# A change to a kernel

A Trainium2 kernel in Tile for eight cores. Each change is traced through the code before it is run; then its result is given, and at the end why.

## The inputs

From the reference program:

~~~python
kernel_name = 'mk_xattn_ffn_d1_seqx_r4_c6ec25'
~~~

The reference program's inputs, by name, type and shape, before any split over the cores:

~~~text
x: bfloat16 [16, 128, 256]
ctx_1024: bfloat16 [16, 128, 256]
L0_xattn_wqg: bfloat16 [256]
L0_xattn_bqg: bfloat16 [256]
L0_xattn_wkg: bfloat16 [256]
L0_xattn_bkg: bfloat16 [256]
L0_xattn_wvg: bfloat16 [256]
L0_xattn_bvg: bfloat16 [256]
L0_xattn_wql: bfloat16 [256]
L0_xattn_bql: bfloat16 [256]
L0_xattn_wkl: bfloat16 [256]
L0_xattn_bkl: bfloat16 [256]
L0_xattn_wvl: bfloat16 [256]
L0_xattn_bvl: bfloat16 [256]
L0_xattn_wp: bfloat16 [256]
L0_xattn_bp: bfloat16 [256]
L0_ffn_gate_w: bfloat16 [256, 8]
L0_ffn_w1: bfloat16 [8, 256, 1024]
L0_ffn_b1: bfloat16 [8, 1024]
L0_ffn_w2: bfloat16 [8, 1024, 256]
L0_ffn_b2: bfloat16 [8, 256]
~~~

## The kernel

This version passes the check below.

~~~python
from contextlib import ExitStack
import concourse.bass as bass
import concourse.tile as tile
from concourse import mybir
from concourse.libnrt import PhysicalAddress, get_dma_mask_from_physical, logical_to_physical_core_id
BF = mybir.dt.bfloat16
F16 = mybir.dt.float16
F32 = mybir.dt.float32
I32 = mybir.dt.int32
ALU = mybir.AluOpType
ACTF = mybir.ActivationFunctionType
AX = mybir.AxisListType
ET = mybir.EngineType
def input_shard_spec():
    ax = ("core_a", "core_b", "hbm")
    return {
        "x": (ax, None, None),
        "ctx_1024": (ax, None, None),
        "L0_ffn_w1": (None, None, "hbm"),
        "L0_ffn_b1": (None, "hbm"),
        "L0_ffn_w2": (None, "hbm", None),
    }
def kernel(tc, ins, outs):
    nc = tc.nc
    P = 128
    NW = (5, 2, 6, 8, 6, 10)
    x, ctx, out = ins["x"], ins["ctx_1024"], outs[0]
    L = lambda n: ins["L0_xattn_" + n]
    row = lambda ap: ap[:].unsqueeze(0)
    V, A, G, T, S = nc.vector, nc.scalar, nc.gpsimd, nc.tensor, nc.sync
    with (
        tc.sbuf_pool(name="const", bufs=1) as cp,
        tc.sbuf_pool(name="wk", bufs=1) as wp,
        tc.sbuf_pool(name="wgt", bufs=1) as wg,
        tc.sbuf_pool(name="hp", bufs=2) as hp,
        tc.psum_pool(name="po_", bufs=2) as pp,
        tc.manual_schedule(engines={ET.PE, ET.Activation, ET.DVE, ET.Pool, ET.SP}),
        ExitStack() as late,
    ):
        early = ExitStack()
        pa = early.enter_context(tc.psum_pool(name="pa", bufs=3))
        ph = early.enter_context(tc.psum_pool(name="ph", bufs=3))
        def bank(shape, dt, name, pool=None):
            pool = pool or pa
            return pool.tile(shape, dt, name=name, tag="bank")
        xs = wp.tile([P, 2, 256], BF, name="xs")
        cs = wp.tile([P, 2, 256], BF, name="cs")
        wq = cp.tile([P, 2, 256], BF, name="wq")
        krow = cp.tile([P, 2, 2, 256], BF, name="krow")
        brow = cp.tile([P, 2, 256], BF, name="brow")
        vv = cp.tile([5, 256], BF, name="vv")
        wpr = cp.tile([1, 256], BF, name="wpr")
        gw = cp.tile([P, 2, 8], BF, name="gw")
        b1r = cp.tile([P, 128], BF, name="b1r")
        b2r = cp.tile([P, 256], BF, name="b2r")
        w1t = [wg.tile([P, 2, 512], BF, name=f"w1_{e}") for e in range(8)]
        w2t = [wg.tile([P, 4, 256], BF, name=f"w2_{e}") for e in range(8)]
        def load_w(i):
            e = i // 2
            if i % 2 == 0:
                S.dma_start(out=w1t[e][:], in_=ins["L0_ffn_w1"][e, :, :].rearrange("(k p) f -> p k f", p=P))
            else:
                S.dma_start(out=w2t[e][:], in_=ins["L0_ffn_w2"][e, :, :].rearrange("(t p) d -> p t d", p=P))
        vrow = lambda i: vv[i:i + 1, :]
        A.preload_act_table_set("natural_log_exp_and_others")
        S.dma_start(out=xs[:], in_=x[:, :, :].rearrange("b n c -> n b c"))
        A.dma_start(out=cs[:], in_=ctx[:, :, :].rearrange("b n c -> n b c"))
        bro = lambda n: row(L(n)).to_broadcast([P, 256])
        S.dma_start(out=krow[:, 0, 0, :], in_=bro("wkg"))
        A.dma_start(out=wq[:, 0, :], in_=bro("wqg"))
        S.dma_start(out=krow[:, 0, 1, :], in_=bro("wkl"))
        A.dma_start(out=wq[:, 1, :], in_=bro("wql"))
        S.dma_start(out=gw[:], in_=ins["L0_ffn_gate_w"][:, :].rearrange("(k p) e -> p k e", p=P))
        S.dma_start(out=wpr[:], in_=row(L("wp")))
        S.dma_start(out=vrow(0), in_=row(L("bp")))
        ident = cp.tile([P, P], BF, name="ident")
        V.memset(ident[:], 0.0)
        V.memset(b1r[:], 0.0)
        V.memset(b2r[:], 0.0)
        G.affine_select(out=ident[:], in_=ident[:], compare_op=ALU.not_equal, fill=1.0, base=0, pattern=[[-1, P]], channel_multiplier=1)
        for i, n in ((0, "bqg"), (1, "bql")):
            G.dma_start(out=brow[:, i, :], in_=bro(n))
        for i, n in ((0, "bkg"), (1, "bkl")):
            G.dma_start(out=krow[:, 1, i, :], in_=bro(n))
        for i, n in ((2, "wvl"), (4, "bvl")):
            G.dma_start(out=vrow(i), in_=row(L(n)))
        load_w(0)
        for i, n in ((1, "wvg"), (3, "bvg")):
            S.dma_start(out=vrow(i), in_=row(L(n)))
        for i in range(1, 3):
            load_w(i)
        S.dma_start(out=b1r[0:32, :], in_=ins["L0_ffn_b1"][:, :].rearrange("e (t f) -> (e t) f", f=128))
        load_w(3)
        load_w(4)
        S.dma_start(out=b2r[0:8, :], in_=ins["L0_ffn_b2"][:, :])
        for i in range(5, 10):
            load_w(i)
        tri = cp.tile([P, P], BF, name="tri")
        ones = cp.tile([P, P], BF, name="ones")
        tie = cp.tile([1, 2, 8], BF, name="tie")
        epsc = cp.tile([P, 1], F32, name="epsc")
        aTb = [wp.tile([P, 4, P], BF, name=f"aTb{b}") for b in range(2)]
        V.memset(ones[:], 1.0)
        step1 = cp.tile([P, 18], F32, name="step1")
        mskp = cp.tile([P, 2, 9], BF, name="mskp")
        msk = mskp[:, :, 0:8]
        V.memset(mskp[:], 0.0)
        V.memset(step1[:], 1.0)
        V.memset(step1[:, 8:9], 0.0)
        mcs = cp.tile([P, 19], BF, name="mcs")
        V.memset(mcs[:, 0:1], 0.0)
        V.memset(epsc[:], 1e-5)
        ci = wp.tile([1, 19], I32, name="ci")
        for i, c in enumerate((1, 2, 256)):
            V.memset(ci[0:1, i:i + 1], c)
        least = cp.tile([1, 2, 8], F32, name="least")
        V.memset(least[0:1, 0, :], 1.0)
        V.memset(least[0:1, 1, :], 0.0)
        cx = wp.tile([1, 16], I32, name="cx")
        gz = cp.tile([P, 2, 2, 2, 8], BF, name="gz")
        V.memset(gz[:], 0.0)
        for b in range(2):
            V.memset(aTb[b][:], 0.0)
        ctp = bank([P, 2, 2, 128], BF, "ctp")
        xtp = bank([P, 2, 2, 128], BF, "xtp")
        warm = [bank([P, 4, 128], F32, "warm0")]
        def keep_warm(n, wide=False):
            for _ in range(n):
                if wide:
                    T.matmul(warm[-1][:], lhsT=ones[:], rhs=ones[:].unsqueeze(1).to_broadcast([P, 4, 128]), start=True, stop=True)
                else:
                    T.matmul(warm[-1][:, 0, :], lhsT=ones[:], rhs=ones[:], start=True, stop=True)
        keep_warm(NW[0], True)
        yT = wp.tile([P, 2, 768], BF, name="yT")
        yP = wp.tile([P, 2, 768], BF, name="yP")
        yr = wp.tile([P, 2, 512], BF, name="yr")
        xo = wp.tile([P, 2, 768], BF, name="xo")
        xr = wp.tile([P, 2, 768], BF, name="xr")
        yl = [wp.tile([P, 2, 256], BF, name=f"yl{i}") for i in range(7)]
        y7 = wp.tile([P, 2, 768], BF, name="y7")
        for t in yl[0:4]:
            V.memset(t[:], 0.0)
        for t in yl[4:6]:
            A.copy(out=t[:], in_=aTb[0][:].rearrange("p (k a) n -> p k (a n)", k=2))
        st = wp.tile([P, 2, 6], F32, name="st")
        mv = wp.tile([P, 2, 2], F32, name="mv")
        rs = wp.tile([P, 2], F32, name="rs")
        q0 = wp.tile([P, 2, 256], BF, name="q0")
        qq = wp.tile([P, 2, 2, 256], BF, name="qq")
        kk = [wp.tile([P, 2, 256], BF, name=f"kk{b}") for b in range(2)]
        gmean = cp.tile([P, 8], F32, name="gmean")
        gwc = cp.tile([P, 2, 8], F32, name="gwc")
        wp2 = cp.tile([P, 2], F32, name="wp2")
        xT = wp.tile([P, 2, 2, 128], BF, name="xT")
        cT = wp.tile([P, 2, 2, 128], BF, name="cT")
        colp = bank([P, 12], F32, "colp", ph)
        for b in range(2):
            V.bn_stats(out=st[:, b, :], in_=xs[:, b, :])
            V.bn_aggr(out=mv[:, b, :], in_=st[:, b, :])
            A.activation(out=rs[:, b:b + 1], in_=mv[:, b, 1:2], func=ACTF.Ln, bias=epsc[:], scale=1.0)
            A.activation(out=rs[:, b:b + 1], in_=rs[:, b:b + 1], func=ACTF.Exp, scale=-0.5)
        def mk_kk(eng, b, g):
            eng.tensor_tensor(out=kk[b][:, g, :], in0=cs[:, b, :], in1=krow[:, 0, g, :], op=ALU.mult)
        def mk_q0(b):
            V.tensor_scalar(out=q0[:, b, :], in0=xs[:, b, :], scalar1=mv[:, b, 0:1], scalar2=rs[:, b:b + 1], op0=ALU.subtract, op1=ALU.mult)
        def mk_qq(b, g):
            V.tensor_tensor(out=qq[:, b, g, :], in0=q0[:, b, :], in1=wq[:, g, :], op=ALU.mult)
        mk_kk(G, 1, 0)
        mk_kk(V, 0, 0)
        mk_q0(0)
        mk_kk(V, 0, 1)
        mk_qq(0, 0)
        mk_qq(0, 1)
        mk_q0(1)
        mk_kk(V, 1, 1)
        mk_qq(1, 0)
        for h in range(2):
            for b in range(2):
                T.transpose(ctp[:, h, b, :], cs[:, b, h * 128:(h + 1) * 128], ident[:])
        for h in range(2):
            for b in range(2):
                T.transpose(xtp[:, h, b, :], xs[:, b, h * 128:(h + 1) * 128], ident[:])
        A.copy(out=cT[:], in_=ctp[:])
        A.copy(out=xT[:], in_=xtp[:])
        scs = [bank([P, 4, 64], F32, f"sc{b}", ph) for b in range(2)]
        begun = {}
        def sc_mm(b, bq, bk, gs=(0, 1), stop=False):
            for g in gs:
                for p in range(2):
                    for u in range(2):
                        c = p * 128 + u * 64
                        lt = brow[:, g, c:c + 64] if bq else qq[:, b, g, c:c + 64]
                        rt = krow[:, 1, g, c:c + 64] if bk else kk[b][:, g, c:c + 64]
                        T.matmul(scs[b][u * 64:(u + 1) * 64, g * 2 + p, :], lhsT=lt, rhs=rt, start=(b, u) not in begun, stop=(stop and g == 1 and p == 1), skip_group_check=True)
                        begun[b, u] = True
        mxs = [wp.tile([P, 2, 4], F32, name=f"mx{b}") for b in range(2)]
        def row_max(b):
            V.tensor_reduce(out=mxs[b][:, 0, :], in_=scs[b][:], axis=AX.X, op=ALU.max)
        def neg_max(b):
            V.tensor_scalar(out=mxs[b][:, 1, :], in0=mxs[b][:, 0, :], scalar1=-1.0 / 16.0, scalar2=None, op0=ALU.mult)
        a, c = (0,), (1,)
        keep_warm(NW[1])
        sc_mm(0, True, False)
        sc_mm(0, True, True, a)
        sc_mm(0, False, False, a)
        sc_mm(0, False, True, a)
        sc_mm(0, False, False, c)
        sc_mm(0, True, True, c)
        sc_mm(0, False, True, c, stop=True)
        row_max(0)
        mk_qq(1, 1)
        sc_mm(1, True, True)
        for h in range(2):
            T.matmul(colp[:, 8 + h:9 + h], lhsT=wpr[0:1, h * 128:(h + 1) * 128], rhs=ones[0:1, 0:1], start=True, stop=True)
        for k in range(2):
            T.matmul(colp[:, 0:8], lhsT=ones[:], rhs=gw[:, k, :], start=(k == 0), stop=(k == 1))
        sc_mm(1, True, False)
        for g in range(2):
            sc_mm(1, False, True, (g,))
            sc_mm(1, False, False, (g,), stop=True)
        colb = bank([P, 2, 6], BF, "colb", pp)
        b1c = cp.tile([P, 32], F32, name="b1c")
        for h in range(2):
            T.transpose(colb[:, h, 0:5], vv[:, h * 128:(h + 1) * 128], ident[0:5, 0:5])
        keep_warm(NW[2])
        neg_max(0)
        V.tensor_scalar(out=gmean[:], in0=colp[:, 0:8], scalar1=1.0 / 256.0, scalar2=None, op0=ALU.mult)
        V.tensor_scalar(out=wp2[:], in0=colp[:, 8:10], scalar1=2.0, scalar2=None, op0=ALU.mult)
        V.tensor_tensor(out=gwc[:], in0=gw[:], in1=gmean[:].unsqueeze(1).to_broadcast([P, 2, 8]), op=ALU.subtract)
        tiei = cp.tile([1, 2, 8], F32, name="tiei")
        G.iota(tiei[:], pattern=[[0, 2], [1, 8]], base=0, channel_multiplier=0, allow_small_or_imprecise_dtypes=True)
        G.tensor_scalar(out=tie[:], in0=tiei[:], scalar1=-1e-30, scalar2=None, op0=ALU.mult)
        gh = cp.tile([P, 2, 2, 8], BF, name="gh")
        gwp = cp.tile([P, 2, 8], F32, name="gwp")
        gph = cp.tile([P, 2, 2, 8], BF, name="gph")
        G.tensor_copy(out=gh[:, 0, :, :], in_=gwc[:])
        G.tensor_tensor(out=gh[:, 1, :, :], in0=gwc[:], in1=gh[:, 0, :, :], op=ALU.subtract)
        G.tensor_tensor(out=gwp[:], in0=gwc[:], in1=wp2[:].unsqueeze(2).to_broadcast([P, 2, 8]), op=ALU.mult)
        G.tensor_copy(out=gph[:, 0, :, :], in_=gwp[:])
        G.tensor_tensor(out=gph[:, 1, :, :], in0=gwp[:], in1=gph[:, 0, :, :], op=ALU.subtract)
        for u in range(2):
            G.tensor_copy(out=gz[u * 64:(u + 1) * 64, u, :, :, :], in_=gph[u * 64:(u + 1) * 64, :, :, :])
        w64 = cp.tile([P, 2, 2, 64], BF, name="w64")
        for p in range(2):
            V.tensor_scalar(out=w64[:, :, p, :], in0=ident[:].rearrange("k (u d) -> k u d", u=2), scalar1=wp2[:, p:p + 1], scalar2=None, op0=ALU.mult)
        vT = {(g, h): wp.tile([P, 2, 128], BF, name=f"vT{g}{h}") for g in range(2) for h in range(2)}
        exs = [wp.tile([P, 4, 64], F32, name=f"ex{b}") for b in range(2)]
        sms = [wp.tile([P, 4], F32, name=f"sm{b}") for b in range(2)]
        ats = [wp.tile([P, 4, 64], BF, name=f"at{b}") for b in range(2)]
        rcs = [wp.tile([P, 4], F32, name=f"r{b}") for b in range(2)]
        vcol = cp.tile([P, 2, 6], F32, name="vcol")
        bpc = cp.tile([P, 2], BF, name="bpc")
        def recip(b, js):
            V.reciprocal(out=rcs[b][:, js], in_=sms[b][:, js])
        def norm_a(b, js):
            V.tensor_tensor(out=ats[b][:, js, :], in0=exs[b][:, js, :], in1=rcs[b][:, js].unsqueeze(2).to_broadcast([P, 2, 64]), op=ALU.mult)
        ja, jb = slice(0, 2), slice(2, 4)
        def mk_vT(eng, g, h):
            eng.tensor_scalar(out=vT[g, h][:], in0=cT[:, h, :, :], scalar1=vcol[:, h, 1 + g:2 + g], scalar2=vcol[:, h, 3 + g:4 + g], op0=ALU.mult, op1=ALU.add)
        for j in range(4):
            A.activation(out=exs[0][:, j, :], in_=scs[0][:, j, :], func=ACTF.Exp, scale=1.0 / 16.0, bias=mxs[0][:, 1, j:j + 1], accum_out=sms[0][:, j:j + 1])
        row_max(1)
        V.tensor_copy(out=vcol[:, :, 0:5], in_=colb[:, :, 0:5])
        V.tensor_copy(out=bpc[:], in_=colb[:, :, 0])
        neg_max(1)
        for j in range(4):
            A.activation(out=exs[1][:, j, :], in_=scs[1][:, j, :], func=ACTF.Exp, scale=1.0 / 16.0, bias=mxs[1][:, 1, j:j + 1], accum_out=sms[1][:, j:j + 1])
        recip(0, ja)
        mk_vT(V, 0, 0)
        norm_a(0, ja)
        recip(0, jb)
        mk_vT(V, 1, 1)
        norm_a(0, jb)
        recip(1, ja)
        norm_a(1, ja)
        recip(1, jb)
        norm_a(1, jb)
        mk_vT(G, 0, 1)
        mk_vT(G, 1, 0)
        iotap1 = cp.tile([P, 512], F16, name="iotap1")
        G.affine_select(out=tri[:], in_=ones[:], compare_op=ALU.is_ge, fill=0.0, base=0, pattern=[[1, P]], channel_multiplier=-1)
        G.iota(iotap1[:], pattern=[[1, 512]], base=1, channel_multiplier=0, allow_small_or_imprecise_dtypes=True)
        for t in (xo, xr):
            G.memset(t[:, :, 512:768], 0.0)
        zps = bank([P, 2, 8], F32, "zps", ph)
        def z_pre():
            T.matmul(zps[:], lhsT=ones[0:1, :], rhs=tie[:], start=True, stop=False, skip_group_check=True)
            for b in range(2):
                for p in range(2):
                    for l in range(2):
                        T.matmul(zps[:, b, :], lhsT=xT[:, p, b, :], rhs=gh[:, l, p, :], start=False, stop=False, skip_group_check=True)
            for p in range(2):
                for l in range(2):
                    T.matmul(zps[:], lhsT=bpc[:, p:p + 1].to_broadcast([P, P]), rhs=gh[:, l, p, :].unsqueeze(1).to_broadcast([P, 2, 8]), start=False, stop=False, skip_group_check=True)
        pos = []
        def po_pre(b):
            po = bank([P, 256], F32, f"po{b}", pp)
            T.matmul(po[:], lhsT=ident[:], rhs=xs[:, b, :], start=True, stop=False, skip_group_check=True)
            T.matmul(po[:], lhsT=ones[0:1, :], rhs=vv[0:1, :], start=False, stop=False, skip_group_check=True)
            pos.append(po)
        po_pre(0)
        po_pre(1)
        z_pre()
        keep_warm(NW[3])
        wps, whi = [None] * 2, [None] * 2
        atps = [[None] * 2 for _ in range(2)]
        def w_mm(b):
            wps[b] = bank([P, 4, 2, 8], F32, f"wps{b}")
            for j in range(4):
                for u in range(2):
                    T.matmul(wps[b][u * 64:(u + 1) * 64, j, :, :], lhsT=ats[b][:, j, :], rhs=gz[:, u, :, j % 2, :], start=(j == 0), stop=(j == 3), skip_group_check=True)
        def tr_mm(b):
            atps[b] = [bank([P, 4, 64], F32, f"atp{b}{u}", (pa, ph)[b]) for u in range(2)]
            for j in range(4):
                for u in range(2):
                    sl = slice(u * 64, (u + 1) * 64)
                    T.matmul(atps[b][u][sl, j, :], lhsT=ats[b][:, j, :], rhs=w64[:, u, j % 2, :], start=True, stop=True)
        def a_ev(b):
            if b == 0:
                A.copy(out=aTb[b][0:64, :, 0:64], in_=atps[b][0][0:64, :, :])
            else:
                V.tensor_copy(out=aTb[b][0:64, :, 0:64], in_=atps[b][0][0:64, :, :])
            A.copy(out=aTb[b][64:128, :, 64:128], in_=atps[b][1][64:128, :, :])
        def w_ev(b):
            whi[b] = wp.tile([P, 4, 8], BF, name=f"whi{b}")
            with nc.allow_low_precision(reason="sum of two fp32, rounded once"):
                V.tensor_reduce(out=whi[b][:], in_=wps[b][:].rearrange("p j l e -> p j e l"), axis=AX.X, op=ALU.add)
        def z_mm(b):
            for j in range(4):
                g, p = j // 2, j % 2
                T.matmul(zps[:, b, :], lhsT=vT[g, p][:, b, :], rhs=whi[b][:, j, :], start=False, stop=(j == 3), skip_group_check=True)
        def po_mm(b):
            for p in range(2):
                for g in range(2):
                    T.matmul(pos[b][:, p * 128:(p + 1) * 128], lhsT=vT[g, p][:, b, :], rhs=aTb[b][:, g * 2 + p, :], start=False, stop=(p == 1 and g == 1), skip_group_check=True)
        m8 = wp.tile([P, 2, 8], F32, name="m8")
        st2 = wp.tile([P, 2, 6], F32, name="st2")
        mv2 = wp.tile([P, 2, 2], F32, name="mv2")
        rs2 = wp.tile([P, 2], F32, name="rs2")
        nmr = wp.tile([P, 2], F32, name="nmr")
        xn = wp.tile([P, 2, 256], BF, name="xn")
        tr_mm(0)
        w_mm(0)
        a_ev(0)
        w_ev(0)
        tr_mm(1)
        w_mm(1)
        po_mm(0)
        a_ev(1)
        w_ev(1)
        po_mm(1)
        z_mm(0)
        z_mm(1)
        cum = bank([P, 32], F32, "cum")
        gp = bank([P, 4, 8], F32, "gp")
        warm.append(bank([P, 4, 128], F32, "warm1"))
        groups = ((1,), (2, 3), (4,), (5,), (6,), (7,))
        slot = {r: (g, i) for g, rs_ in enumerate(groups) for i, r in enumerate(rs_)}
        mine = wp.tile([P, 2, 256], BF, name="mine")
        every = [wp.tile([P, len(rs_), 512], BF, name=f"every{g}") for g, rs_ in enumerate(groups)]
        with tc.collective(replica_groups=[list(range(8))], shared_outs=[xr[:], cx[:], yr[:]] + [t[:] for t in every], sems=3 + len(groups)) as cc:
            xsem, ysem, csem = cc.sems[0:3]
            def to_peer(sem, moves):
                for arm in tc.SwitchCoreId([ET.Pool], n=128):
                    me, peer = (logical_to_physical_core_id(arm.logical ^ i, arm.node_id_4, trn_type="TRN2") for i in (0, 1))
                    pa_ = PhysicalAddress.from_phys(peer, node_id=arm.node_id_4)
                    mask = get_dma_mask_from_physical(me, peer)
                    assert bin(mask).count("1") == 16
                    for dst, src in moves:
                        cc.remote_dma(dst, src, remote_sem=sem, pid=pa_.pnc, routing_id=pa_.rid, dma_engine_mask=mask)
            V.bn_stats(out=st2[:, 0, :], in_=pos[0][:])
            V.bn_aggr(out=mv2[:, 0, :], in_=st2[:, 0, :])
            T.matmul(cum[:], lhsT=b1r[0:32, :], rhs=ident[0:32, 0:32], start=True, stop=True)
            def rstd(b):
                A.activation(out=rs2[:, b:b + 1], in_=mv2[:, b, 1:2], func=ACTF.Ln, bias=epsc[:], scale=1.0)
                A.activation(out=rs2[:, b:b + 1], in_=rs2[:, b:b + 1], func=ACTF.Exp, scale=-0.5)
            rstd(0)
            for b in range(2):
                V.max(out=m8[:, b, :], in_=zps[:, b, :])
            for b in range(2):
                V.tensor_scalar(out=mskp[:, b, 0:8], in0=zps[:, b, :], scalar1=m8[:, b, 1:2], scalar2=None, op0=ALU.is_ge)
            V.tensor_tensor_scan(out=mcs[:, 1:19], data0=step1[:], data1=mskp[:].rearrange("p b e -> p (b e)"), initial=0.0, op0=ALU.mult, op1=ALU.add)
            def norm_x(b):
                V.scalar_tensor_tensor(out=nmr[:, b:b + 1], in0=mv2[:, b, 0:1], scalar=-1.0, in1=rs2[:, b:b + 1], op0=ALU.mult, op1=ALU.mult)
                A.activation(out=xn[:, b, :], in_=pos[b][:], func=ACTF.Identity, scale=rs2[:, b:b + 1], bias=nmr[:, b:b + 1])
            norm_x(0)
            A.copy(out=b1c[:], in_=cum[:])
            V.bn_stats(out=st2[:, 1, :], in_=pos[1][:])
            keep_warm(NW[4])
            for b in range(2):
                T.matmul(gp[:, 1 + b, :], lhsT=tri[:], rhs=mskp[:, b, 0:8], start=(b == 0), stop=False, skip_group_check=True)
            T.matmul(gp[:, 2, :], lhsT=ones[:], rhs=mskp[:, 0, 0:8], start=False, stop=False, skip_group_check=True)
            for b in range(2):
                T.matmul(gp[:, 1:4, :], lhsT=ones[:], rhs=mcs[:, 9 * b:9 * b + 8].unsqueeze(1).to_broadcast([P, 3, 8]), start=False, stop=False, skip_group_check=True)
            for b in range(2):
                T.matmul(gp[:, 0, :], lhsT=ones[:], rhs=mskp[:, b, 0:8], start=False, stop=(b == 1), skip_group_check=True)
            keep_warm(NW[5])
            pm = wp.tile([P, 2, 8], F32, name="pm")
            V.tensor_tensor(out=pm[:], in0=gp[:, 1:3, :], in1=msk, op=ALU.mult)
            V.bn_aggr(out=mv2[:, 1, :], in_=st2[:, 1, :])
            rstd(1)
            G.memset(yl[6][:], 0.0)
            g8 = wp.tile([P, 2, 8], F32, name="g8")
            for b in range(2):
                V.max(out=g8[:, b, :], in_=pm[:, b, :])
            V.scalar_tensor_tensor(out=ci[0:1, 3:19].rearrange("p (a e) -> p a e", a=2), in0=gp[0:1, 0:4:3, :], scalar=512.0, in1=least[:], op0=ALU.min, op1=ALU.max)
            to_peer(csem, [(cx[:], ci[0:1, 3:19])])
            gate = wp.tile([1, 2, 8], I32, name="gate")
            S.dma_start(out=gate[:, 0, :], in_=ci[0:1, 11:19])
            load_w(10)
            load_w(11)
            pc = [[wp.tile([P, 512], BF, name=f"p{c}_{b}") for b in range(2)] for c in range(2)]
            for b in range(2):
                for c in range(2):
                    V.tensor_scalar(out=pc[c][b][:], in0=iotap1[:], scalar1=g8[:, b, c:c + 1], scalar2=None, op0=ALU.is_equal)
                    if (b, c) == (0, 0):
                        norm_x(1)
            A.preload_act_table(ACTF.Gelu)
            og = wp.tile([P, 2, 8], F32, name="og")
            s1 = wp.tile([P, 2], F32, name="s1")
            sg = wp.tile([P, 2], F32, name="sg")
            pb = wp.tile([P, 512], BF, name="pb")
            V.tensor_tensor(out=pb[:], in0=pc[0][1][:], in1=pc[1][1][:], op=ALU.add)
            cst, regs = {}, {0: {}, 1: {}}
            base = {0: 0, 1: 8}
            why = "counts of 256 tokens, each expert at most once per token"
            engs = (("pe", T, ET.PE), ("act", A, ET.Activation), ("dve", V, ET.DVE))
            def load_counts(own, key, eng, et):
                if key == "dve":
                    src = ci[0:1, 0:19] if own == 0 else cx[0:1, 0:16]
                    _, v = nc.values_load_multi_w_load_instructions(src, engines=[et], min_val=0, max_val=512, skip_runtime_bounds_check_because="clamped to 512")
                    offs[own, key], v = v[-8:], [nc.s_assert_within(i, 1, 256, skip_runtime_bounds_check_because=why) for i in v[:-8]]
                else:
                    src = ci[0:1, 0:11] if own == 0 else cx[0:1, 0:8]
                    _, v = nc.values_load_multi_w_load_instructions(src, engines=[et], min_val=1, max_val=256, skip_runtime_bounds_check_because=why)
                if own == 0:
                    cst[key], v = v[0:3], v[3:]
                r1, r2, r256 = cst[key]
                un = (r1, r1)
                shp = [[(r1, n), un if key == "pe" else (r256, r2), un, un] for n in v]
                sets = [(key, base[own], shp)]
                if key == "pe":
                    sets.append(("pe0", base[own] + 16, [[(0, n), un, un, un] for n in v]))
                if key == "act":
                    sets.append((key + "1", base[own] + 16, [[(r1, n), un, un, un] for n in v]))
                for k, b0, sh in sets:
                    rg = regs[own][k] = [eng.shape_register(b0 + i) for i in range(8)]
                    for i in (0, 1):
                        eng.move_shape(rg[4 * i:4 * i + 4], sh[4 * i:4 * i + 4])
            offs = {}
            def load_offs(own, key, et):
                src = ci[0:1, 11:19] if own == 0 else cx[0:1, 8:16]
                _, v = nc.values_load_multi_w_load_instructions(src, engines=[et], min_val=0, max_val=512, skip_runtime_bounds_check_because="clamped to 512")
                offs[own, key] = v
            for i in (1, 2):
                load_counts(0, *engs[i])
            for b in range(2):
                V.scalar_tensor_tensor(out=og[:, b, :], in0=zps[:, b, :], scalar=m8[:, b, 0:1], in1=pm[:, b, :], op0=ALU.is_ge, op1=ALU.mult)
            cc.wait_inc(csem, 16, acquire=[cx[:]])
            load_counts(1, *engs[1])
            dz = wp.tile([P, 2], F32, name="dz")
            G.tensor_tensor(out=dz[:], in0=m8[:, :, 0], in1=m8[:, :, 1], op=ALU.subtract)
            G.tensor_tensor(out=dz[:], in0=dz[:], in1=rs2[:], op=ALU.mult)
            G.memset(y7[:, :, 256:512], 0.0)
            th = wp.tile([P, 2], F32, name="th")
            wsl = wp.tile([P, 2, 2], F32, name="wsl")
            ths = wp.tile([P, 2], F32, name="ths")
            dg = [[wp.tile([P, P], BF, name=f"dg{c}{b}") for b in range(2)] for c in range(2)]
            hTs, pws, ys, xls = {}, {}, {}, {}
            NO = 2
            seq = [(0, e) for e in range(NO)] + [(1, e) for e in range(8)] + [(0, e) for e in range(NO, 8)]
            PL = NO + 7
            def prep(v):
                o, e = seq[v]
                if e == 0:
                    xls[v] = (xo, xr)[o]
                    return
                xls[v] = hp.tile([P, 2, 256], BF, name="xl", bufs=6)
                V.tensor_copy(out=xls[v][:], in_=(xo, xr)[o][:, :, bass.ds(offs[o, "dve"][e], 256)])
            def fc1(v):
                o, e = seq[v]
                hTs[v] = hp.tile([P, 4, 256], BF, name="hT", bufs=4)
                rp, ra = regs[o]["pe"][e], regs[o]["act"][e]
                for f2 in range(2):
                    hb = bank([P, 2, 256], F32, "hb", eps[f2])
                    for i in range(2):
                        f = 2 * f2 + i
                        c = e * 4 + f
                        if f2 == 0:
                            T.matmul(hb[:, i, :].shape_from_register(rp), lhsT=b1r[:], rhs=ident[:, c:c + 1].to_broadcast([P, 256]).shape_from_register(regs[o]["pe0"][e]),
                                     start=(i == 0), stop=False, skip_group_check=True)
                        for k in range(2):
                            T.matmul(hb[:, i, :].shape_from_register(rp), lhsT=w1t[e][:, k, f * 128:(f + 1) * 128],
                                     rhs=xls[v][:, k, 0:256].shape_from_register(rp), start=(f2 == 1 and i == 0 and k == 0), stop=(k == 1), skip_group_check=True)
                    if f2 == 0:
                        A.activation(out=hTs[v][:, 0:2, :].shape_from_register(ra), in_=hb[:].shape_from_register(ra), func=ACTF.Gelu)
                    else:
                        r1 = regs[o]["act1"][e]
                        for i in range(2):
                            A.activation(out=hTs[v][:, 2 + i, :].shape_from_register(r1), in_=hb[:, i, :].shape_from_register(r1), func=ACTF.Gelu, bias=b1c[:, e * 4 + 2 + i:e * 4 + 3 + i])
            def fc2(v):
                o, e = seq[v]
                rp, rd = regs[o]["pe"][e], regs[o]["dve"][e]
                yb = bank([P, 2, 256], F32, "yb", eps[v % 2])
                if o == 0:
                    for k in range(2):
                        T.matmul(yb[:, k, :].shape_from_register(rp), lhsT=b2r[:, k * 128:(k + 1) * 128], rhs=ident[:, e:e + 1].to_broadcast([P, 256]).shape_from_register(regs[o]["pe0"][e]),
                                 start=(k == 0), stop=False, skip_group_check=True)
                for f in range(4):
                    for k in range(2):
                        T.matmul(yb[:, k, :].shape_from_register(rp), lhsT=w2t[e][:, f, k * 128:(k + 1) * 128],
                                 rhs=hTs[v][:, f, :].shape_from_register(rp), start=(o == 1 and f == 0 and k == 0), stop=(f == 3), skip_group_check=True)
                V.tensor_copy(out=yl[6 if v == 14 else v % 6][:].shape_from_register(rd), in_=yb[:].shape_from_register(rd))
            def put(v):
                o, e = seq[v]
                eng, key = (V, "dve") if v > PL - 3 else (G, "pool")
                eng.tensor_copy(out=(y7 if v == 15 else (yT, yP)[o])[:, :, bass.ds(offs[o, key][e], 256)], in_=yl[6 if v == 14 else v % 6][:])
            def ptp(q):
                pt = bank([P, 256], F32, "ptp", eps[(q + 1) % 2])
                for b in range(2):
                    for c in range(2):
                        T.matmul(pt[:, b * 128:(b + 1) * 128], lhsT=pc[c][b][:, q * 128:(q + 1) * 128], rhs=dg[c][b][:], start=(b == 0 and c == 0), stop=(c == 1), skip_group_check=True)
                pws[q] = wp.tile([P, 256], BF, name=f"pw{q}")
                A.copy(out=pws[q][:], in_=pt[:])
            yps = {}
            def y_ev(q):
                ys[q] = wp.tile([P, 256], BF, name=f"y{q}")
                if q == 2:
                    V.tensor_copy(out=ys[q][:], in_=yps[q][:])
                else:
                    A.copy(out=ys[q][:], in_=yps[q][:])
            def trans_r(q):
                yps[q] = y01[:, q, :] if q < 2 else bank([P, 256], F32, "yp", eps[q % 2])
                for k in range(2):
                    T.matmul(yps[q][:, k * 128:(k + 1) * 128], lhsT=yr[:, k, q * 128:(q + 1) * 128], rhs=ident[:], start=(q != 1 and k == 0), stop=False, skip_group_check=True)
            def trans(q, y=yT):
                for k in range(2):
                    T.matmul(yps[q][:, k * 128:(k + 1) * 128], lhsT=y[:, k, q * 128:(q + 1) * 128], rhs=ident[:], start=False, stop=(k == 1 and (q == 1 or y is y7)), skip_group_check=True)
            def comb_mm(q, bs=(0, 1)):
                for b in bs:
                    T.matmul(pos[b][:], lhsT=pws[q][:, b * 128:(b + 1) * 128], rhs=ys[q][:], start=False, stop=(q == 3), skip_group_check=True)
            load_offs(0, "pool", ET.Pool)
            gx = [[bank([P, 256], F32, f"gx{i}{k}", (ph, pa)[i]) for k in range(2)] for i in range(2)]
            for n, (b, p) in enumerate(((0, pc[0][0]), (0, pc[1][0]), (1, pb))):
                if n == 2:
                    load_counts(0, *engs[0])
                for i in range(2):
                    for k in range(2):
                        T.matmul(gx[i][k][:], lhsT=xn[:, b, k * 128:(k + 1) * 128], rhs=p[:, i * 256:(i + 1) * 256], start=(n == 0), stop=(n == 2))
            load_counts(1, *engs[0])
            for i in range(2):
                V.tensor_copy(out=xo[:, 0, i * 256:(i + 1) * 256], in_=gx[i][0][:])
                A.copy(out=xo[:, 1, i * 256:(i + 1) * 256], in_=gx[i][1][:])
            A.activation(out=th[:], in_=dz[:], func=ACTF.Tanh, scale=0.5)
            early.close()
            eps = [late.enter_context(tc.psum_pool(name=f"ep{i}", bufs=3)) for i in range(2)]
            S.dma_start(out=gate[:, 1, :], in_=xo[0:1, 1, 496:512].bitcast(I32))
            for i in range(12, 16):
                load_w(i)
            prep(0)
            fc1(0)
            to_peer(xsem, [(xr[:, k, 0:512], xo[:, k, 0:512]) for k in range(2)])
            cc.wait_inc(xsem, 32, acquire=[xr[:]])
            load_offs(1, "pool", ET.Pool)
            load_counts(1, *engs[2])
            prep(1)
            V.tensor_reduce(out=s1[:], in_=og[:], axis=AX.X, op=ALU.max)
            V.tensor_tensor(out=sg[:], in0=s1[:], in1=g8[:, :, 0], op=ALU.is_equal)
            G.memset(yT[:, :, 256:512], 0.0)
            G.tensor_scalar(out=sg[:], in0=sg[:], scalar1=2.0, scalar2=1.0, op0=ALU.mult, op1=ALU.subtract)
            G.tensor_tensor(out=ths[:], in0=th[:], in1=sg[:], op=ALU.mult)
            for c in range(2):
                G.tensor_scalar(out=wsl[:, :, c], in0=ths[:], scalar1=0.5 - c, scalar2=0.5, op0=ALU.mult, op1=ALU.add)
            for v in (2, 3, 4):
                prep(v)
            ahead = {PL - 1: PL + 1, PL: PL + 1}
            nxt = 1
            for v in range(16):
                while nxt <= min(15, ahead.get(v, v + 2)):
                    fc1(nxt)
                    nxt += 1
                if v == 15:
                    y01 = bank([P, 2, 256], F32, "y01", eps[0])
                    for q in range(2):
                        trans_r(q)
                if v == 15:
                    put(14)
                fc2(v)
                if v < 12:
                    put(v)
                if v + 5 < 16:
                    prep(v + 5)
                if v < 2:
                    for b in range(2):
                        V.tensor_scalar(out=dg[v][b][:], in0=ident[:], scalar1=wsl[:, b, v:v + 1], scalar2=None, op0=ALU.mult)
                if 12 < v < 15:
                    put(v - 1)
                if v == 15:
                    put(15)
                    for q in (2, 3):
                        trans_r(q)
                    for q in range(4):
                        trans(q)
                    for q in range(2):
                        y_ev(q)
                if 3 < v < 8:
                    ptp(v - 4)
                if v == PL:
                    to_peer(ysem, [(yr[:, k, :], yP[:, k, 0:512]) for k in range(2)])
                    cc.wait_inc(ysem, 32, acquire=[yr[:]])
            for q in (2, 3):
                trans(q, y7)
            for q in (2, 3):
                y_ev(q)
            for q in range(2):
                comb_mm(q)
            for b in range(2):
                for q in (2, 3):
                    comb_mm(q, (b,))
            V.tensor_copy(out=mine[:, 0, :], in_=pos[0][:])
            A.copy(out=mine[:, 1, :], in_=pos[1][:])
            for arm in tc.SwitchCoreId([ET.Pool, ET.SP, ET.Activation], n=128):
                r = arm.logical % 8
                phys = [logical_to_physical_core_id(arm.logical - r + i, arm.node_id_4, trn_type="TRN2") for i in range(8)]
                if r == 0:
                    far = {0: 0, 4: 1, 6: 2, 2: 4}
                    gs = sorted(enumerate(groups), key=lambda t: (far[(phys[t[1][0]] ^ phys[0]) & 6] + 2 * (t[1][0] & 1) * (phys[t[1][0]] // 2 != phys[0] // 2), t[1]))
                    for g, rs_ in gs:
                        cc.wait_inc(cc.sems[3 + g], sum(bin(get_dma_mask_from_physical(phys[i], phys[0])).count("1") for i in rs_), acquire=[every[g][:]])
                    S.dma_start(out=out[0:2, :, :].rearrange("b n c -> n b c"), in_=mine[:])
                    for n, (g, rs_) in enumerate(gs):
                        (A, S)[n % 2].dma_start(out=out[2 * rs_[0]:2 * rs_[-1] + 2, :, :].rearrange("q n c -> n q c"),
                                                in_=every[g][:].rearrange("p r (b c) -> p (r b) c", b=2))
                else:
                    pa_ = PhysicalAddress.from_phys(phys[0], node_id=arm.node_id_4)
                    g, i = slot[r]
                    cc.remote_dma(every[g][:, i, :], mine[:].rearrange("p b c -> p (b c)"), remote_sem=cc.sems[3 + g], pid=pa_.pnc, routing_id=pa_.rid,
                                  dma_engine_mask=get_dma_mask_from_physical(phys[r], phys[0]))
~~~

## The check

Each version is built for the chip and then run in the instruction-level simulator with its race detector on. The run must end, and the outputs must be finite and agree with the reference within bounds. A version can fail by a data race, a semaphore race, a deadlock, NaN or inf, wrong values, a read of memory that it has not written, or a refusal by the build. The simulator fills memory that was never written with NaN and refuses most reads of bytes that still belong to an earlier tile. Tile gives a tile its slot at its first write; tiles of one tag take their slots in the order in which the code first writes them, while other ready work may be reordered; a deadlock over slots is found when the kernel is built.

## Change 1, to the kernel above

~~~diff
--- before.py
+++ after.py
@@ -426,7 +426,7 @@
             why = "counts of 256 tokens, each expert at most once per token"
             engs = (("pe", T, ET.PE), ("act", A, ET.Activation), ("dve", V, ET.DVE))
             def load_counts(own, key, eng, et):
-                if key == "dve":
+                if key == "dve" or (key, own) == ("act", 0):
                     src = ci[0:1, 0:19] if own == 0 else cx[0:1, 0:16]
                     _, v = nc.values_load_multi_w_load_instructions(src, engines=[et], min_val=0, max_val=512, skip_runtime_bounds_check_because="clamped to 512")
                     offs[own, key], v = v[-8:], [nc.s_assert_within(i, 1, 256, skip_runtime_bounds_check_because=why) for i in v[:-8]]
@@ -467,7 +467,7 @@
             ths = wp.tile([P, 2], F32, name="ths")
             dg = [[wp.tile([P, P], BF, name=f"dg{c}{b}") for b in range(2)] for c in range(2)]
             hTs, pws, ys, xls = {}, {}, {}, {}
-            NO = 2
+            NO = 3
             seq = [(0, e) for e in range(NO)] + [(1, e) for e in range(8)] + [(0, e) for e in range(NO, 8)]
             PL = NO + 7
             def prep(v):
@@ -501,20 +501,25 @@
             def fc2(v):
                 o, e = seq[v]
                 rp, rd = regs[o]["pe"][e], regs[o]["dve"][e]
-                yb = bank([P, 2, 256], F32, "yb", eps[v % 2])
+                yb = bank([P, 2, 256], F32, "yb", eps[v % 2]) if v < 15 else [bank([P, 256], F32, f"yb{k}", eps[k]) for k in range(2)]
+                ybk = lambda k: yb[k][:] if v == 15 else yb[:, k, :]
                 if o == 0:
                     for k in range(2):
-                        T.matmul(yb[:, k, :].shape_from_register(rp), lhsT=b2r[:, k * 128:(k + 1) * 128], rhs=ident[:, e:e + 1].to_broadcast([P, 256]).shape_from_register(regs[o]["pe0"][e]),
-                                 start=(k == 0), stop=False, skip_group_check=True)
+                        T.matmul(ybk(k).shape_from_register(rp), lhsT=b2r[:, k * 128:(k + 1) * 128], rhs=ident[:, e:e + 1].to_broadcast([P, 256]).shape_from_register(regs[o]["pe0"][e]),
+                                 start=(k == 0 or v == 15), stop=False, skip_group_check=True)
                 for f in range(4):
                     for k in range(2):
-                        T.matmul(yb[:, k, :].shape_from_register(rp), lhsT=w2t[e][:, f, k * 128:(k + 1) * 128],
+                        T.matmul(ybk(k).shape_from_register(rp), lhsT=w2t[e][:, f, k * 128:(k + 1) * 128],
                                  rhs=hTs[v][:, f, :].shape_from_register(rp), start=(o == 1 and f == 0 and k == 0), stop=(f == 3), skip_group_check=True)
-                V.tensor_copy(out=yl[6 if v == 14 else v % 6][:].shape_from_register(rd), in_=yb[:].shape_from_register(rd))
+                if v == 15:
+                    for (eng, key), k in zip(((V.tensor_copy, "dve"), (A.copy, "act")), range(2)):
+                        eng(out=y7[:, k, bass.ds(offs[0, key][e], 256)], in_=yb[k][:, 0:256])
+                else:
+                    V.tensor_copy(out=yl[6 if v == 14 else v % 6][:].shape_from_register(rd), in_=yb[:].shape_from_register(rd))
             def put(v):
                 o, e = seq[v]
                 eng, key = (V, "dve") if v > PL - 3 else (G, "pool")
-                eng.tensor_copy(out=(y7 if v == 15 else (yT, yP)[o])[:, :, bass.ds(offs[o, key][e], 256)], in_=yl[6 if v == 14 else v % 6][:])
+                eng.tensor_copy(out=(yT, yP)[o][:, :, bass.ds(offs[o, key][e], 256)], in_=yl[6 if v == 14 else v % 6][:])
             def ptp(q):
                 pt = bank([P, 256], F32, "ptp", eps[(q + 1) % 2])
                 for b in range(2):
@@ -581,9 +586,8 @@
                     nxt += 1
                 if v == 15:
                     y01 = bank([P, 2, 256], F32, "y01", eps[0])
-                    for q in range(2):
+                    for q in range(4):
                         trans_r(q)
-                if v == 15:
                     put(14)
                 fc2(v)
                 if v < 12:
@@ -596,9 +600,6 @@
                 if 12 < v < 15:
                     put(v - 1)
                 if v == 15:
-                    put(15)
-                    for q in (2, 3):
-                        trans_r(q)
                     for q in range(4):
                         trans(q)
                     for q in range(2):
~~~

### Trace

1. The hunks in order.
   - `load_counts`: the own-side ACT load takes the 19-word branch and fills `offs[0, "act"]`.
   - - `NO = 3`: this moves `seq`, `PL`, `ahead` and the tests on `v` that are written with `PL`.
   - `fc2`: at v = 15 `yb` becomes two `[P, 256]` F32 PSUM tiles, one per pool of `eps`, tag "bank". The `start` flags change, and the evacuation goes straight into `y7` by DVE (k = 0) and ACT (k = 1), 256 columns each.
   - `put`: loses its `y7` case.
   - Main loop: `trans_r` for all four q comes before `fc2(15)`, and `put(15)` is gone.

2. Is the ACT load legal and complete? The `src` is `ci[0:1, 0:19]`. Words 0..2 come from the memsets of 1, 2 and 256. Words 3..18 come from the one DVE `scalar_tensor_tensor` before `to_peer(csem, ...)`. `offs[own, key], v = v[-8:], [... v[:-8]]` leaves 11 values, of which `cst` takes 3 and 8 remain as counts. That matches the old slice `0:11`. For own = 1 ACT still takes the else branch with 8 words. `offs = {}` sits after the function definition but before the calls `load_counts(0, *engs[i])`. The name `offs[0, "act"]` therefore exists long before v = 15. ACT now keeps eight more scalar values; its register total cannot be formed from the printed lines.

3. `NO = 3` by hand. `seq` is own e = 0, 1, 2 at v = 0..2, peer e = 0..7 at v = 3..10, and own e = 3..7 at v = 11..15. PL = 10, the last peer visit, and the hand-off `if v == PL` follows `put(10)`, so all eight peer results are in `yP`. `prep(1)` and `prep(2)` use `offs[0, "dve"]`. `prep(3)` has e == 0 and takes `xr` without a slot. `prep(4)` uses `offs[1, "dve"]`, loaded by `load_counts(1, *engs[2])` just before `prep(1)`. `fc1(3)` is issued at v = 1, and its `regs[1]` entries are all loaded before the loop. `ahead = {9: 11, 10: 11}`: at v = 9 `fc1` reaches 11, at v = 10 nothing new, at v = 11 it reaches 13. At most three `hT` tiles are live against four. The schedule holds.

4. Which puts happen? `v < 12` puts 0..11 at once, v = 13 puts 12, v = 14 puts 13, and v = 15 puts 14. Visit 15 no longer needs one because `fc2(15)` writes `y7`. The engine split `v > PL - 3` becomes v ≥ 8 on DVE. Peer puts 3..7 are on Pool and 8..10 on DVE, into overlapping windows of `yP`; they are ordinary tile writes that Tile orders. Own puts 0..2 are on Pool, 11..14 on DVE. Each put writes 256 columns and the next covers the tail of the one before; `put(14)` reads `yl[6]`, zeroed by `G.memset(yl[6][:], 0.0)`. The tail behind expert 6 is therefore zero where expert 7 sits, and `y7` adds expert 7. Nothing is lost here.

5. Could the slots jam at v = 15? In `eps[0]`, `y01`, then `yp` for q = 2, then `yb0`: three live tiles against `bufs=3`. In `eps[1]`, `yp` for q = 3 and `yb1`. The tiles before them are `hb` of `fc1(14)` and `fc1(15)`, read by ACT Gelu, and `yb` of v = 12 and 14 (eps[0]) and of v = 13 (eps[1]), read by the DVE copies into `yl`. Neither reader waits on anything that comes after on PE. `trans_r` waits for `yr`, whose acquire stood at v = 10. No further "bank" tile is written after `yb1`. No cycle appears.

6. The `start` flags at v = 15. o = 0, so the bias matmul with `start=(k == 0 or v == 15)` opens each bank; the four w2 matmuls have `start` false because `o == 1` fails. The two tiles are in different banks, so neither clears the other's written bits; the Trainium skill's PSUM page gives the zero region as one 2 KiB bank. The sums accumulate properly. DVE and ACT then read different banks, so there is no collision.

7. Is the evacuation's width the width that was written? The writers are `ybk(k).shape_from_register(rp)`, with `rp = regs[0]["pe"][7]`, built from `shp = [[(r1, n), un ...`. Step is 1 and count is n, where n is the count of expert 7. The bias matmul uses the same output shape, with `pe0` only making the source step 0. PE therefore writes columns 0..n-1 of each `yb[k]`. The reader is `eng(out=y7[:, k, bass.ds(offs[0, key][e], 256)], in_=yb[k][:, 0:256])`, with a fixed 256.

8. How large is n? Each core pairs 256 tokens with two experts, 512 picks over eight experts, clamped to 1..256 by `why`. The mean is 64. n = 256 would need every token to choose expert 7. With n = 64, columns 64..255 of both tiles are read and no instruction wrote them under this tile.

9. Does anything else fill those columns? No memset of `yb` exists, and `start=True` clears bits, not data, and adds no columns. The removed path did not have this: `yb[:].shape_from_register(rd)` read exactly n columns into `yl[3]`, fully initialised by `V.memset(t[:], 0.0)`, and `put(15)` then read 256 SBUF columns. The other reads of `hb` and `yb` all take n by register.

10. Would the garbage matter to values? Expert 7 is last, so its window from offset 512 - n puts columns n..255 at `y7` positions 512..767, and `trans` reads only up to 512. The numbers would come out right. The check, however, looks at the read itself: those PSUM bytes were last written by an earlier "bank" tile such as an `hb`, or a `gx` before the pools were reopened, and a read of bytes that still belong to an earlier tile is refused.

11. Remaining places. `y7[:, :, 256:512]` is zeroed by Pool before the loop, and the two writers touch different k rows. `trans(q, y7)` runs for q = 2, 3 after them. An ACT write to a register offset in SBUF bf16 and an fp32 PSUM read are both legal for that engine.

12. Weighing: the schedule, slots, flags and new register loads close. The 256-column read of a PSUM tile written to only n columns is met on every schedule for any n below 256. It is expected to be refused as a read of another tile's leftover bytes; if the bytes counted as never written they would hold the NaN fill, the weaker alternative.

Verdict before the run: it reads memory that it has not written, or goes out of bounds (chance of passing: 10 in 100).

### Result

The version read memory that it had not written, or went out of bounds.

~~~text
concourse.bass_interp.WorkerFailure: Worker process crashed during simulation: 4 (exit code 1)
Worker 4 raised RuntimeError: Attempt to read data for psum tensor yb1_2028 (id: 79) accessed memory that's potentially conflicting with
- hb_1609 (line 45, id: 60)
~~~

## Trying a fix

Step 7 found this: at v = 15 the ACT copy reads all 256 columns of `yb1`, while PE wrote only n; the remaining bytes still belong to `hb_1609`. `yb0` has the same slip. The full-width bias matmul can define both tails and keep the direct evacuation.

~~~diff
--- before.py
+++ after.py
@@ -504,7 +504,8 @@
                 yb = bank([P, 2, 256], F32, "yb", eps[v % 2]) if v < 15 else [bank([P, 256], F32, f"yb{k}", eps[k]) for k in range(2)]
                 ybk = lambda k: yb[k][:] if v == 15 else yb[:, k, :]
+                sized = lambda ap, r: ap if v == 15 else ap.shape_from_register(r)
                 if o == 0:
                     for k in range(2):
-                        T.matmul(ybk(k).shape_from_register(rp), lhsT=b2r[:, k * 128:(k + 1) * 128], rhs=ident[:, e:e + 1].to_broadcast([P, 256]).shape_from_register(regs[o]["pe0"][e]),
+                        T.matmul(sized(ybk(k), rp), lhsT=b2r[:, k * 128:(k + 1) * 128], rhs=sized(ident[:, e:e + 1].to_broadcast([P, 256]), regs[o]["pe0"][e]),
                                  start=(k == 0 or v == 15), stop=False, skip_group_check=True)
                 for f in range(4):
~~~

The opening bias matmul now writes 256 columns of each tile with `start=True`; the w2 matmuls add to the first n. The tails hold the finite bias of expert 7 and land at `y7` columns 512..767, which `trans` never reads. The slot count and registers stay as they were. The main risk is a second fault hidden at the end of visit 15, such as a race around the ACT write at a register offset. Chance of passing: 87 in 100.

The patched version passed the check.

The run confirms that the check accepts both evacuations once each `yb[k]` is written at full width; the patched version was not run on a chip. It cures the fault and keeps the direct copies, giving up the register-sized width of the two bias matmuls at v = 15. The forecast's "`y7` columns 512..767" is false for the tails: they land at 512 to 767 - n.

## Why change 1 failed

A PSUM tile may be read only where it was written since it took its slot, a rule that comes from the stated check. Before the change, `rd` kept the evacuation to n columns, and the 256-column read met only initialised SBUF. By the code a chip would likely be unharmed (not run): the leftovers land at `y7` column 512 and above, and `trans` stops at 512.

The trace in hindsight. Steps 7 to 9 decided it. Step 8 is false in "clamped to 1..256 by `why`": `why` is only the text given to an unchecked assertion, while the code's clamp is `scalar=512.0` with `ALU.min` and `least` with `ALU.max`, hence 1 to 512 for counts. Step 10 is false in "`y7` positions 512..767": column n lands at 512 and column 255 at 767 - n, so 512 to 703 for n = 64. Its conclusion about values still holds. The first result settles step 10's choice of earlier tenant as `hb`, rules out step 12's NaN alternative as the first failure, and shows that step 2's uncounted registers did not stop the build. The patched version passed with the slots, the `start` flags and the ACT offset load of the change left in place.

To carry over. When a change replaces a register-shaped evacuation of a PSUM tile by a fixed-width one, compare the width read with the width the matmuls write; harmless padding downstream does not make the leftover columns readable under the checker.
